# A change to a kernel

A Trainium2 kernel in raw Bass. Each change is traced through the code before it is run; then its result is given, and at the end why.

## The inputs

From the reference program:

~~~python
kernel_name = 'mk_xattn_ffn_d2_seqx_r8_fd53e4'
~~~

The reference program's inputs, by name, type and shape:

~~~text
x: float32 [4, 256, 256]
ctx_1024: float32 [4, 256, 128]
fside_BxSx2_0: float32 [4, 256, 2]
L0_xattn_in_proj_w: float32 [256, 128]
L0_xattn_conv_w: float32 [256, 1, 4]
L0_xattn_conv_b: float32 [256]
L0_xattn_x_proj_w: float32 [40, 256]
L0_xattn_dt_proj_w: float32 [256, 8]
L0_xattn_dt_proj_b: float32 [256]
L0_xattn_A_log: float32 [256, 16]
L0_xattn_D: float32 [256]
L0_ffn_w_gate: float32 [8, 256]
L0_ffn_w1: float32 [8, 704, 256]
L0_ffn_w2: float32 [8, 256, 704]
L0_ffn_w3: float32 [8, 704, 256]
L1_xattn_Wq: float32 [256, 256]
L1_xattn_Wkv: float32 [128, 512]
L1_xattn_Wout: float32 [256, 256]
L1_xattn_bout: float32 [256]
L1_ffn_ln_w: float32 [256]
L1_ffn_ln_b: float32 [256]
L1_ffn_W1: float32 [1024, 256]
L1_ffn_b1: float32 [1024]
L1_ffn_W2: float32 [256, 1024]
L1_ffn_b2: float32 [256]
~~~

## The kernel

This version passes the check below. Parts that the changes do not touch are left out, as marked.

~~~python
from contextlib import ExitStack
from functools import partial
import numpy as np
import concourse.bass as bass
from concourse import mybir
P = 128
B, L, H = 4, 256, 256
T = B * L
NT = T // P
CTX = 128
DI, NST, DTR, TAPS = 256, 16, 8, 4
ND = DI // P
PADL = L + TAPS - 1
E, I = 8, 704
# ... lines 15 to 17 left out
NHEAD, HD = 32, 8
HPU = 4
UNITS = B * NHEAD // HPU
HS = 32
# ... lines 22 to 28 left out
F32, BF16, F16 = mybir.dt.float32, mybir.dt.bfloat16, mybir.dt.float16
# ... lines 30 to 35 left out
def _columns(*sizes):
    at, out = 0, {}
    for name, n in sizes:
        out[name] = (at, at + n)
        at += n
    return out, at
# ... lines 42 to 48 left out
FILLED = 3
def need(eng, sem, value):
    if not isinstance(value, int) or value > 0:
        eng.wait_ge(sem, value)
def skewed(eng, count, stages, turn=2):
    late = max(s for s, _ in stages)
    first = late + late % 2 + turn
    loops = (count - first) // turn
    if loops < 2:
        loops = 0
    def peeled(r):
        for s, stage in stages:
            if 0 <= r - s < count:
                stage(r - s, (r - s) % turn)
    for r in range(first):
        peeled(r)
    if loops:
        with eng.Fori(0, loops) as v:
            for j in range(turn):
                for s, stage in stages:
# ... lines 69 to 74 stand in the diff
            if 0 <= r - late < count:
                stage(r - late)
def build(nc, x, ctx_t, mix, dt_proj, route, w13, w2, late, ffn_w1, ffn_w2, con, con16, bc_select, ident_b, out,
          upto=4):
    routed = nc.dram_tensor("routed_rows", (SLOT_TILES * P, H), F32, kind="Internal").ap()
    expert_out = nc.dram_tensor("expert_rows", (SLOT_TILES * P, H), F32, kind="Internal").ap()
    with ExitStack() as ctx:
        def sb(name, shape, dt=F32):
            return ctx.enter_context(nc.sbuf_tensor(name, shape, dt))
        def sem(name):
            return ctx.enter_context(nc.semaphore(name))
        ps = ctx.enter_context(nc.psum_tensor("ps", [P, 8, 512], F32))
        xa = sb("resid", [P, NT, H])
        zrow = sb("zeros", [P, H])
        xn = sb("normed", [P, NT, H])
        ctxt = sb("ctx_t", [P, T])
# ... lines 91 to 94 left out
        cons16 = sb("constants16", [P, 3 * P], F16)
# ... lines 96 to 114 left out
        w13h = weights[:, 0:E * W13E].bitcast(F16).rearrange("p (e m k n two) -> p e m k n two", e=E, m=2, k=2, two=2)
        chunks = weights[:, 0:E * W13E].rearrange("p (i n) -> p i n", n=SPLIT)
        chunks_h = weights[:, 0:E * W13E].bitcast(F16).rearrange("p (i n two) -> p i n two", n=SPLIT, two=2)
        NSPLIT = E * W13E // SPLIT
        w2s = weights[:, E * W13E:].rearrange("p (e j n) -> p e j n", e=E, j=KI)
        class Carve:
            def __init__(self, base, at=0):
                self.base, self.at = base, at
            def __call__(self, n, dt=F32):
                words = n if dt in (F32, I32, U32) else (n + 1) // 2
                got = self.base[:, self.at:self.at + words]
                self.at += words
                assert self.at <= self.base.shape[1], (self.at, self.base.shape)
# ... lines 128 to 132 left out
        ident16, before16, ones16 = (cons16[:, i * P:(i + 1) * P] for i in range(3))
# ... lines 134 to 148 left out
        c2.at = EARLY * W13E + 16 * P + T // 2 + 3 * ND * T
# ... lines 150 to 156 left out
        in_x, in_mix, in_misc, in_con, in_late, in_ffnw, out_done, zeroed = map(
            sem, ("in_x", "in_mix", "in_misc", "in_con", "in_late", "in_ffnw", "out_done", "zeroed"))
        in_w13, in_w13_next, in_w2, w_scaled, w_hi, w_lo_dve, w_lo_pool, w_placed, row_low = map(
            sem, ("in_w13", "in_w13_next", "in_w2", "w_scaled", "w_hi", "w_lo_dve", "w_lo_pool", "w_placed", "row_low"))
        in_ffn2 = sem("in_ffn2")
        ln_stats, ln_mv, ln_sd, ln_out, ln_chain = map(sem, ("ln_stats", "ln_mv", "ln_sd", "ln_out", "ln_chain"))
        dve_step, act_step = sem("dve_step"), sem("act_step")
        zero_pad, proj_mm, proj_copied, conv_done, u_done = map(
            sem, ("zero_pad", "proj_mm", "proj_copied", "conv_done", "u_done"))
        xproj_mm, bc_top, dtl_copied, dt_mm, sp_parts, bc_split, dt_ready, a_ready = map(
            sem, ("xproj_mm", "bc_top", "dtl_copied", "dt_mm", "sp_parts", "bc_split", "dt_ready", "a_ready"))
        b_mm, c_mm, c_copied, decay_done, drive_done, scan_done, prod_done, y_mm = map(
            sem, ("b_mm", "c_mm", "c_copied", "decay_done", "drive_done", "scan_done", "prod_done", "y_mm"))
        gate_done, gated, yt_mm, mixed = map(sem, ("gate_done", "gated", "yt_mm", "mixed"))
        xnt_mm, xnt_copied, logit_mm, picked, rank_mm, slots_ready, scattered = map(
            sem, ("xnt_mm", "xnt_copied", "logit_mm", "picked", "rank_mm", "slots_ready", "scattered"))
        wt_mm, wt_copied, wquant = map(sem, ("wt_mm", "wt_copied", "wquant"))
        row_in = [sem(f"row_in{i}") for i in range(2)]
        row_out = [sem(f"row_out{i}") for i in range(2)]
        row_mm, rowt_copied, up_mm, silu_done, h_done, ht_mm, ht_copied, down_mm, down_copied = map(
            sem, ("row_mm", "rowt_copied", "up_mm", "silu_done", "h_done", "ht_mm", "ht_copied", "down_mm",
                  "down_copied"))
        gathered = [sem(f"gathered{i}") for i in range(4)]
        combined = sem("combined")
        stack_zero, v_copied, roped, cast_hi, stacked, q_mm, rope_tab, sin_done = map(
            sem, ("stack_zero", "v_copied", "roped", "cast_hi", "stacked", "q_mm", "rope_tab", "sin_done"))
        k_mm, v_mm, k_saved, v_saved, k_roped, rope_step, sin_signed, stack_ones = map(
            sem, ("k_mm", "v_mm", "k_saved", "v_saved", "k_roped", "rope_step", "sin_signed", "stack_ones"))
        q_raw, pq_step, stacked_late, vst_zero = map(sem, ("q_raw", "pq_step", "stacked_late", "vst_zero"))
        y_saved = sem("y_saved")
# ... lines 187 to 194 stand in the diff
        o_rec, fq_chain, f2_chain, hq_ready = map(
            sem, ("o_rec", "fq_chain", "f2_chain", "hq_ready"))
        hq_mm, hq_copied, f1_mm, gelu_done, fq_done, ft_mm, ft_copied, f2_mm, f2_done = map(
            sem, ("hq_mm", "hq_copied", "f1_mm", "gelu_done", "fq_done", "ft_mm", "ft_copied", "f2_mm",
                  "f2_done"))
        c = Carve(work)
        rt = [c(NT * E) for _ in range(12)]
        rt_lut = c(NT * LUTN)
        mask16 = c(NT * E, F16)
        small = [c(NT) for _ in range(6)]
        cum = c(4 * E)
        texp = c((SLOT_TILES + 1) * E)
        xnt_at = c.at
        xnt = c(2 * T).rearrange("p (k t) -> p k t", k=2)
        fwq = c(2 * T, BF16)
        fw_scr = [c(64) for _ in range(4)]
        c = Carve(work, xnt_at)
        xg = [c(H) for _ in range(2)]
        xgt = [[c(2 * P, F16) for _ in range(2)] for _ in range(2)]
# ... lines 214 to 219 left out
        assert c.at <= xnt_at
# ... lines 221 to 225 left out
        rounded = [c(SPLIT, F16) for _ in range(5)]
# ... lines 227 to 230 left out
        assert PRE * NST == PRE_EARLY - PRE_FROM and PRE_TO <= (EARLY + 1) * W13E
        c = Carve(weights)
        gat = [[c(H) for _ in range(2)] for _ in range(4)]
        late_s = c(LATE_N)
        late_end = c.at
        qst = c(UNITS * 2 * P, F16).rearrange("p (u t r) -> p u t r", u=UNITS, t=2)
        kst = c(UNITS * 2 * P, F16).rearrange("p (u t r) -> p u t r", u=UNITS, t=2)
        vst = c(UNITS * 2 * P).rearrange("p (u t r) -> p u t r", u=UNITS, t=2)
        rope_b = c(NT * H)
        orec = [c(4 * 2 * HPU) for _ in range(2)]
        rope_at = c.at
        rope_a = c(NT * H)
        xnt3 = c(2 * T).rearrange("p (k t) -> p k t", k=2)
        c = Carve(weights, rope_at)
        ost = c(UNITS * L).rearrange("p (u q) -> p u q", u=UNITS)
        bias_parts = c(F + H, BF16)
# ... lines 247 to 254 stand in the diff
        attnt = xnt3
        c = Carve(weights, late_end)
        xb = c(NT * H, BF16).rearrange("p (t h) -> p t h", t=NT)
        hn = c(NT * H)
        hb = c(NT * H, BF16)
        hqb = c(NT * H, BF16)
        hqt = c(2 * T, BF16).rearrange("p (k t) -> p k t", k=2)
        qs = [c(NT * H // BLK) for _ in range(4)]
        f1 = [c(F, BF16) for _ in range(2)]
        g1 = [c(F, BF16) for _ in range(2)]
        gy = [c(F, BF16) for _ in range(2)]
        gq = [c(F, BF16) for _ in range(2)]
        gqt = [c(F, BF16).rearrange("p (k t) -> p k t", k=F // P) for _ in range(2)]
        fs = [[c(F // BLK) for _ in range(4)] for _ in range(2)]
        f2 = [c(H, BF16) for _ in range(2)]
        r4 = [c(H, BF16) for _ in range(2)]
# ... lines 271 to 273 left out
        bank16 = [ps[:, b, :].bitcast(F16) for b in range(8)]
# ... lines 275 to 279 left out
        def of_units(st, t):
            return st.rearrange("p (b g) t (j r) -> p b g t j r", b=B, r=HS)[:, t // 2, :, t % 2]
        @block.sync
        def _(sp):
# ... lines 284 to 292 left out
            if upto >= 2:
# ... lines 294 to 300 left out
                sp.dma_start(routed.rearrange("(i p) h -> p i h", p=P),
                             zrow[:].unsqueeze(1).broadcast_to([P, SLOT_TILES, H])).then_inc(zeroed, 16)
# ... lines 303 to 314 left out
                def load_rows(i, b):
                    need(sp, row_mm, i - 1)
                    sp.dma_start(xg[b], routed[bass.ds(i * P, P), :]).then_inc(row_in[b], 16)
                def store_rows(i, b):
                    sp.wait_ge(down_copied, i + 1)
                    sp.dma_start(expert_out[bass.ds(i * P, P), :], yrow[b]).then_inc(row_out[b], 16)
                skewed(sp, SLOT_TILES, [(0, load_rows), (3, store_rows)])
            if upto >= 3:
                sp.wait_ge(down_mm, SLOT_TILES)
                sp.dma_start(late_s, late).then_inc(in_late, 16)
# ... lines 325 to 328 left out
            else:
                with sp.Fori(0, NT) as t:
                    sp.wait_ge(f2_done, t + 1)
                    sp.dma_start(out[bass.ds(t * P, P), :], xa[:, bass.ds(t, 1), :].rearrange("p a h -> p (a h)")) \
# ... lines 333 to 335 left out
        def _(pool):
# ... lines 337 to 353 left out
            for t in range(NT):
                for s in range(2):
                    pool.indirect_dma_start(
                        routed, bass.IndirectOffsetOnAxis(ap=slots_i[:, s, t:t + 1].bitcast(U32), axis=0),
# ... lines 358 to 365 left out
            for t in range(NT):
# ... lines 367 to 369 left out
                cs = ang[:, 64 + t * 8:72 + t * 8].unsqueeze(1).broadcast_to([P, NHEAD, HD])
                sn = sin8[:, t * 8:t * 8 + 8].unsqueeze(1).broadcast_to([P, NHEAD, HD])
# ... lines 372 to 380 left out
            for t in range(NT):
                need(pool, combined, t - 3)
                for s in range(2):
                    pool.indirect_dma_start(
                        gat[t % 4][s], None, expert_out,
                        bass.IndirectOffsetOnAxis(ap=slots_i[:, s, t:t + 1].bitcast(U32), axis=0),
# ... lines 387 to 389 left out
            nc.gpsimd.memset(qst.rearrange("p u t r -> p (u t r)").bitcast(U32), 0).then_inc(stack_zero, 1)
            pool.wait_ge(vst_zero, 1)
            nc.gpsimd.memset(vst.rearrange("p u t (j r) -> p (u t j) r", r=HS)[:, :, 8:9], 1.0) \
              .then_inc(stack_zero, 1)
            pool.wait_ge(stack_zero, 2)
            def stack_q(t):
# ... lines 396 to 399 left out
                cs = ang[:, 64 + t * 8:72 + t * 8].unsqueeze(1).broadcast_to([P, NHEAD, HD])
                sn = sin8[:, t * 8:t * 8 + 8].unsqueeze(1).broadcast_to([P, NHEAD, HD])
# ... lines 402 to 407 left out
                dst = of_units(qst, t)
# ... lines 409 to 418 left out
            def copy_v(n, b):
                need(pool, pv_mm, n - 1)
                nc.gpsimd.tensor_copy(vu[b % 2], vst[:, bass.ds(n, 1)].rearrange("p a t r -> p (a t) r")) \
                  .then_inc(v_unit, 1)
                if isinstance(n, int) and n in (1, 3, 5):
# ... lines 424 to 426 left out
            skewed(pool, UNITS, [(0, copy_v)], turn=6)
            pool.wait_ge(ln_out, 3 * NT)
            nc.gpsimd.tensor_tensor(xa[:], xa[:], col(LATE, late_s, "bout").unsqueeze(1).broadcast_to([P, NT, H]),
# ... lines 430 to 445 left out
            def scale_f(t, b):
                pool.wait_ge(fy_done, t + 1)
                need(pool, ft_mm, t - 1)
                nc.gpsimd.tensor_tensor(gq[b].rearrange("p (n k) -> p n k", k=BLK),
                                        gy[b].rearrange("p (n k) -> p n k", k=BLK),
                                        fs[b][3].unsqueeze(2).broadcast_to([P, F // BLK, BLK]), ALU.mult) \
# ... lines 452 to 457 left out
            skewed(pool, NT, [(1, scale_f), (3, finish)])
        @block.tensor
        def _(pe):
            mm = nc.tensor.matmul
            pe.wait_ge(in_mix, 48)
            for d in range(ND):
                for h in range(2):
                    last = mm(ps[:, 2 * d + h, :], col(MIX, mixp, "in_proj", d * P, (d + 1) * P),
                              ctxt[:, h * 512:(h + 1) * 512], start=True, stop=True)
                last.then_inc(proj_mm, 1)
            for d in range(ND):
                pe.wait_ge(u_done, d + 1)
                for h in range(2):
                    uh = u[:, d, h * 512:(h + 1) * 512]
                    last = mm(ps[0:96 + DTR, 4 + h, :], col(MIX, mixp, "x_proj", d * (96 + DTR), (d + 1) * (96 + DTR)),
# ... lines 473 to 475 left out
            for d in range(ND):
                for h in range(2):
                    last = mm(ps[:, 2 * d + h, :], dtp[96:96 + DTR, d * P:(d + 1) * P],
# ... lines 479 to 484 left out
            def spread(k):
                n = k % NST
                need(pe, scan_done, k - 1)
                for h in range(2):
                    last = mm(driven(k)[:, h, :], sel[:, n * P:(n + 1) * P], bcst[:, h * 512:(h + 1) * 512],
# ... lines 490 to 492 left out
                for h in range(2):
                    last = mm(ps[:, 4 + h, :], sel[:, (NST + n) * P:(NST + n + 1) * P],
                              bcst[:, h * 512:(h + 1) * 512], start=True, stop=True)
                last.then_inc(c_mm, 1)
            def add_y(k):
# ... lines 498 to 501 left out
                for h in range(2):
                    last = mm(ps[:, 6 + h, :], ident, state[k % 4][:, h * 512:(h + 1) * 512],
# ... lines 504 to 507 left out
            for b in range(B):
                for h in range(2):
                    for d in range(ND):
                        last = nc.tensor.transpose(ps[:, b, h * H + d * P:h * H + (d + 1) * P],
                                                   mixed_y[d][:, b * L + h * P:b * L + (h + 1) * P], ident)
# ... lines 513 to 515 left out
            def transpose_normed(dst_banks, seen, halves=(0, 1)):
                for half in halves:
                    pe.wait_ge(ln_out, seen - (NT // 2 if half == 0 else 0))
                    for k in range(2):
                        for t in range(4):
                            last = nc.tensor.transpose(ps[:, dst_banks + 2 * k + half, t * P:(t + 1) * P],
                                                       xn[:, half * 4 + t, k * P:(k + 1) * P], ident)
# ... lines 523 to 525 left out
            for t in range(NT):
                pe.wait_ge(xnt_copied, 2 + t // 4 * 2)
                for k in range(2):
                    last = mm(ps[:, 0, t * E:(t + 1) * E], xnt[:, k, t * P:(t + 1) * P],
                              col(ROUTE, routep, "w_gate", k * E, (k + 1) * E),
                              start=(t == 0 and k == 0), stop=(t == NT - 1 and k == 1), skip_group_check=True)
            last.then_inc(logit_mm, 1)
            pe.wait_ge(picked, 1)
            mm(ps[:, 1, 0:NT * E], before16, mask16, start=True, stop=False, skip_group_check=True)
            for t in range(NT - 1):
                after = NT - 1 - t
                mm(ps[:, 1, (t + 1) * E:NT * E], ones16,
                   mask16[:, t * E:(t + 1) * E].unsqueeze(1).broadcast_to([P, after, E]),
                   start=False, stop=(t == NT - 2), skip_group_check=True)
            for t in range(NT):
                last = mm(ps[:, 2, 0:E], ones16, mask16[:, t * E:(t + 1) * E], start=(t == 0), stop=(t == NT - 1))
# ... lines 542 to 551 left out
            def project_ctx(g, bank, first, done):
                for t in range(2 * g, 2 * g + 2):
                    last = mm(ps[:, bank, (t % 2) * H:(t % 2 + 1) * H], ctxt[:, t * P:(t + 1) * P],
                              col(ROUTE, routep, "wkv", first, first + H), start=True, stop=True)
# ... lines 556 to 569 left out
            def expert_of(i):
                return pe.value_load(tile_expert[0:1, bass.ds(i, 1)], min_val=0, max_val=E - 1)
            def turn_rows(i, b):
                pe.wait_ge(row_in[b], (i // 2) * 16 + 16 if isinstance(i, int) else (i - b) * 8 + 16)
# ... lines 574 to 577 left out
            def up(i, b):
# ... lines 579 to 581 left out
                parts = ((0, 0), (0, 1), (1, 0))
                for m in range(2):
                    for k in range(2):
                        for n, (px, pw) in enumerate(parts):
                            for h in range(2):
                                last = mm(ps[:, 2 * m + h, 0:IC], xgt[b][px][:, k * P:(k + 1) * P],
                                          w13h[:, bass.ds(e, 1), m, k, h * IC:(h + 1) * IC, pw]
                                          .rearrange("p a n -> p (a n)"), start=(k == 0 and n == 0),
                                          stop=(k == 1 and n == len(parts) - 1))
# ... lines 591 to 600 left out
            def down(i, b):
# ... lines 602 to 604 left out
                for j in range(KI):
                    w = min(P, I - j * P)
                    last = mm(ps[:, 7, 0:H], ht[b][0:w, j, :],
                              w2s[0:w, bass.ds(e, 1), j, :].rearrange("p a n -> p (a n)"),
                              start=(j == 0), stop=(j == KI - 1))
                last.then_inc(down_mm, 1)
            skewed(pe, SLOT_TILES, [(2, turn_h), (0, turn_rows), (1, up), (2, down)])
            if upto < 3:
                return
            pe.wait_ge(in_late, 16)
            pe.wait_ge(down_copied, SLOT_TILES)
            def project_q(g):
                pe.wait_ge(xnt_copied, 6 + g // 2 * 2)
                for t in range(2 * g, 2 * g + 2):
                    for k in range(2):
                        last = mm(ps[:, 4 + g, (t % 2) * H:(t % 2 + 1) * H], xnt3[:, k, t * P:(t + 1) * P],
                                  col(LATE, late_s, "wq", k * H, (k + 1) * H), start=(k == 0), stop=(k == 1))
                last.then_inc(q_mm, 1)
            transpose_normed(0, 3 * NT, (0,))
            project_q(0)
            transpose_normed(0, 3 * NT, (1,))
            for g in range(1, NT // 2):
                project_q(g)
# ... lines 628 to 673 stand in the diff
                need(pe, o_copied, n)
                for t in range(2):
                    for j in range(HPU):
                        last = mm(ps[j * HS:(j + 1) * HS, 7, 0:L], vu[b % 2][:, t, j * HS:(j + 1) * HS],
# ... lines 678 to 688 stand in the diff
                need(pe, o_norm, 2 * g + k - 1)
                for w in range(4):
                    for t in range(2):
                        last = nc.tensor.transpose(ps[:, 2 * k + w // 2, (w % 2 * 2 + t) * P:(w % 2 * 2 + t + 1) * P],
                                                   ost[:, g * 8 + 4 * k + w, t * P:(t + 1) * P], ident)
                last.then_inc(ot_mm, 1)
            def turn_attn(g):
                pe.wait_ge(o_norm, 2 * g + 2)
                need(pe, at_copied, g - 1)
                for k in range(2):
                    for t in range(2):
                        last = nc.tensor.transpose(
                            ps[:, 4 + g % 2, (2 * k + t) * P:(2 * k + t + 1) * P],
                            attn[:, t, g * 8 + 4 * k:g * 8 + 4 * k + 4, :].rearrange("p u r -> p (u r)"), ident)
                last.then_inc(at_mm, 1)
            def project(g):
                pe.wait_ge(at_copied, g + 1)
                need(pe, attn_done, 2 * (g - 1))
                for t in range(2):
                    for k in range(2):
                        last = mm(ps[:, 6 + g % 2, t * H:(t + 1) * H], attnt[:, k, (2 * g + t) * P:(2 * g + t + 1) * P],
# ... lines 710 to 721 left out
            def turn_half(half):
                pe.wait_ge(hq_ready, half + 1)
                for k in range(2):
                    for t in range(4):
                        at = (4 * half + t) * H + k * P
                        last = nc.tensor.transpose(bankb[4 + 2 * half + k][:, t * P:(t + 1) * P], hqb[:, at:at + P],
                                                   identb[:])
                last.then_inc(hq_mm, 1)
            def bias(out, a, b):
                mm(out, thirty_second[0:96, :], bias_parts[0:96, a:b], start=True, stop=False)
# ... lines 732 to 735 left out
            def widen(t, b):
                if isinstance(t, int) and t == 2:
                    turn_half(1)
                if isinstance(t, int) and t == 4:
                    pe.wait_ge(hq_copied, 2)
                need(pe, f_rounded, t - 1)
                for h in range(2):
                    bias(ps[:, 2 * b + h, :], h * 512, (h + 1) * 512)
                    for k in range(2):
                        last = mm(ps[:, 2 * b + h, :], hqt[:, k, bass.ds(t * P, P)], w1q[:, k, h * 512:(h + 1) * 512],
                                  start=False, stop=(k == 1))
                last.then_inc(f1_mm, 1)
            def turn_f(t, b):
                pe.wait_ge(fq_done, t + 1)
                if isinstance(t, int) and t < 2:
# ... lines 751 to 756 left out
            def narrow(t, b):
# ... lines 758 to 760 left out
                for j in range(F // P):
                    last = mm(ps[:, 6 + b, 0:H], gqt[b][:, j, :], w2q[:, j, :], start=False, stop=(j == F // P - 1))
                last.then_inc(f2_mm, 1)
            skewed(pe, NT, [(0, widen), (3, narrow), (2, turn_f)])
        @block.scalar
        def _(act):
            A = nc.scalar.activation
            ln_tiles = [0]
            def deviation(first=0, last=NT):
                ln_tiles[0] += last - first
                act.wait_ge(ln_mv, ln_tiles[0])
                A(sd[:, first:last], mv[:, first:last, 1], ACT.Sqrt, bias=eps_t).then_inc(ln_sd, 1)
            eps_t = EPS
            deviation()
            for d in range(ND):
                act.wait_ge(proj_mm, d + 1)
                for h in range(2):
                    A(xpad[:, d, 2 * h:2 * h + 2, TAPS - 1:], ps[:, 2 * d + h, :].rearrange("p (b l) -> p b l", b=2),
                      ACT.Copy).then_inc(proj_copied, 1)
# ... lines 780 to 783 left out
            A(dtl[96:96 + DTR, :], ps[96:96 + DTR, 4:6, :], ACT.Copy).then_inc(dtl_copied, 1)
            act.wait_ge(zero_pad, 2)
            A(bcst[0:96, :], ps[0:96, 4:6, :], ACT.Copy).then_inc(bc_top, 1)
            A(acoef, col(MIX, mixp, "a_log"), ACT.Exp).then_inc(act_step, 1)
            act.wait_ge(act_step, 1)
            A(acoef, acoef, ACT.Copy, scale=-1.0).then_inc(a_ready, 1)
# ... lines 790 to 808 left out
            def copy_c(k):
                act.wait_ge(c_mm, k + 1)
                need(act, prod_done, k - 1)
                A(crow[k % 2], ps[:, 4:6, :], ACT.Copy).then_inc(c_copied, 1)
            def prescale(k):
                if k == 0:
                    act.wait_ge(in_w13, 16 * EARLY)
                if k % ND == 0:
                    words = weights[:, k // ND * PRE + PRE_FROM:(k // ND + 1) * PRE + PRE_FROM]
                    A(words, words, ACT.Copy, scale=WSCALE).then_inc(w_scaled, 1)
# ... lines 819 to 823 left out
            def round_w(i):
# ... lines 825 to 831 left out
                A(rounded[i % 5], chunks[:, i, :], ACT.Copy, scale=1.0 if i in SPLIT_POOL else WSCALE) \
                    .then_inc(w_hi, 1)
            def place_w(first, last):
                for i in range(first, last):
# ... lines 836 to 839 left out
                    A(chunks_h[:, i, :, 0], rounded[i % 5], ACT.Copy).then_inc(w_placed, 1)
# ... lines 841 to 845 left out
            def copy_normed(dst, bank, seen, steps=range(4)):
                for i in steps:
                    half, k = i // 2, i % 2
                    act.wait_ge(xnt_mm, seen + i + 1)
                    A(dst[:, k, half * 512:(half + 1) * 512], ps[:, bank + 2 * k + half, :], ACT.Copy) \
# ... lines 851 to 855 left out
            A(weights[:, PRE_EARLY:PRE_TO], weights[:, PRE_EARLY:PRE_TO], ACT.Copy, scale=WSCALE) \
                .then_inc(w_scaled, 1)
            place_w(8, 12)
            for m, dst in enumerate((w1q, w2q)):
                for q in range(2):
                    act.wait_ge(wt_mm, 2 * m + q + 1)
                    if m == 0:
                        A(w1q[:, q, :], bankb[4 + q], ACT.Copy).then_inc(wt_copied, 1)
                    else:
                        A(w2q[:, :, q * P:(q + 1) * P], bankb[4 + q].rearrange("p (t r) -> p t r", r=P),
                          ACT.Copy).then_inc(wt_copied, 1)
# ... lines 867 to 870 left out
            for g in range(NT // 2):
                act.wait_ge(v_mm, g + 1)
                A(vraw[:, 2 * g:2 * g + 2, :], ps[:, VB[g], :], ACT.Copy).then_inc(v_saved, 1)
            act.wait_ge(scattered, 32 * NT)
            for g in range(NT // 2):
                act.wait_ge(k_mm, g + 1)
                A(xn[:, 2 * g:2 * g + 2, :], ps[:, KB[g], :], ACT.Copy).then_inc(k_saved, 1)
            act.wait_ge(slots_ready, 1)
            act.wait_ge(logit_mm, 1)
            def copy_rows(i, b):
                act.wait_ge(row_mm, i + 1)
                need(act, up_mm, 2 * i - 2)
                A(xgt[b][0], ps[:, 6, 0:2 * P], ACT.Copy).then_inc(rowt_copied, 1)
                if isinstance(i, int) and i == 0:
# ... lines 885 to 891 left out
            def copy_ht(i, b):
                act.wait_ge(ht_mm, 2 * i + 1)
                need(act, down_mm, i - 1)
                A(ht[b][:, 0:3, :], ps[:, 4, 0:3 * P], ACT.Copy).then_inc(ht_copied, 1)
                act.wait_ge(ht_mm, 2 * i + 2)
                A(ht[b][:, 3:5, :], ps[:, 5, 0:2 * P], ACT.Copy)
                A(ht[b][0:I - 5 * P, 5, :], ps[0:I - 5 * P, 5, 2 * P:3 * P], ACT.Copy).then_inc(ht_copied, 1)
            skewed(act, SLOT_TILES, [(2, copy_ht), (0, copy_rows), (1, silus)])
            if upto < 3:
                return
            def cast_tile(st, src, second, t):
                dst = of_units(st, t)
                src = src.rearrange("p (g j r) -> p g j r", g=8, r=HD)
                A(dst[:, :, :, 0:8], src, ACT.Copy).then_inc(cast_hi, 1)
                A(dst[:, :, :, second:second + 8], src, ACT.Copy).then_inc(cast_hi, 1)
            act.wait_ge(down_mm, SLOT_TILES)
            A(vst.rearrange("p u t r -> p (u t) r"), ident.unsqueeze(1).broadcast_to([P, 2 * UNITS, P]), ACT.Copy,
# ... lines 909 to 911 left out
            for t in range(NT):
                cast_tile(kst, xn[:, t, :], 8, t)
            def stack_v(first, last):
                for t in range(first, last):
                    A(of_units(vst, t)[:, :, :, 0:HD], vraw[:, t, :].rearrange("p (g j r) -> p g j r", g=8, r=HD),
                      ACT.Copy).then_inc(v_copied, 1)
            def save_q(g):
                act.wait_ge(q_mm, g + 1)
                A(rope_a[:, 2 * g * H:2 * (g + 1) * H], ps[:, 4 + g, :], ACT.Copy).then_inc(q_raw, 1)
            act.wait_ge(vst_zero, 1)
            act.wait_ge(v_saved, NT // 2)
            stack_v(0, NT)
            for half in range(2):
                deviation(half * NT // 2, (half + 1) * NT // 2)
                copy_normed(xnt3, 0, 4, (2 * half, 2 * half + 1))
            act.wait_ge(stack_zero, 1)
            for t in range(QD):
                act.wait_ge(roped, t + 1)
                cast_tile(qst, rope_a[:, t * H:(t + 1) * H], 16, t)
                if t == 0:
                    save_q(1)
# ... lines 933 to 956 stand in the diff
                    .then_inc(at_copied, 1)
            if upto < 4:
                return
            deviation(0, NT // 2)
            deviation(0, NT // 2)
            def copy_half(half):
                act.wait_ge(hq_mm, half + 1)
                for k in range(2):
                    last = A(hqt[:, k, half * 512:(half + 1) * 512], bankb[4 + 2 * half + k][:, 0:512], ACT.Copy)
                last.then_inc(hq_copied, 1)
            copy_half(0)
            deviation(NT // 2, NT)
            deviation(NT // 2, NT)
            def round_f(t, b):
                act.wait_ge(f1_mm, t + 1)
                need(act, gelu_done, t - 1)
                A(f1[b], ps[:, 2 * b:2 * b + 2, :], ACT.Copy).then_inc(f_rounded, 1)
            def gelus(t, b):
# ... lines 975 to 977 left out
                if isinstance(t, int) and t == 1:
                    copy_half(1)
            def copy_f(t, b):
                act.wait_ge(ft_mm, t + 1)
                need(act, f2_mm, t - 1)
                A(gqt[b].rearrange("p k t -> p (k t)"), bankb[4 + b], ACT.Copy).then_inc(ft_copied, 1)
            def round_f2(t, b):
                act.wait_ge(f2_mm, t + 1)
                need(act, f2_done, t - 1)
                A(f2[b], ps[:, 6 + b, 0:H], ACT.Copy).then_inc(f2_rounded, 1)
            skewed(act, NT, [(0, round_f), (0, gelus), (2, copy_f), (3, round_f2)])
        @block.vector
        def _(dve):
# ... lines 991 to 1005 left out
            def ln_scale(tiles):
                dve.wait_ge(ln_sd, rounds[0])
                at = slice(tiles[0], tiles[-1] + 1)
                link(v.reciprocal(rs[:, at], sd[:, at]))
            def ln_apply(src, dst, tiles=range(NT), sums_too=False):
# ... lines 1011 to 1015 left out
                if sums_too:
                    for i, t in enumerate(tiles):
                        dve.wait_ge(ln_out, outs[0] - len(tiles) + i + 1)
                        ln_sums(dst, t)
            def ln_apply_affine(src, between, dst, weight, bias, tiles):
# ... lines 1021 to 1025 left out
                for i, t in enumerate(tiles):
# ... lines 1027 to 1035 left out
            for d in range(ND):
# ... lines 1037 to 1039 left out
                link(v.tensor_scalar(acc, xpad[:, d, :, 0:L], w[0], None, ALU.mult))
                for k in range(1, TAPS - 1):
                    link(v.scalar_tensor_tensor(out=acc, in0=xpad[:, d, :, k:k + L], scalar=w[k], in1=acc,
# ... lines 1043 to 1052 left out
            for d in range(ND):
                acc = sp_exp[:, d]
                for i, ((_, shift), sq) in enumerate(zip(LOG1P, sp_squares)):
# ... lines 1056 to 1117 left out
            def mx_quant(dst, src, y, scr, nb):
# ... lines 1119 to 1122 left out
                link(v.tensor_tensor(blocks(y), blocks(src), inv.unsqueeze(2).broadcast_to([P, nb, BLK]), ALU.mult))
                link(v.tensor_scalar(y, y, MAGIC, -MAGIC, ALU.add, ALU.add))
                return v.scalar_tensor_tensor(out=blocks(dst), in0=blocks(y), scalar=127.0,
                                              in1=sc.unsqueeze(2).broadcast_to([P, nb, BLK]), op0=ALU.min,
# ... lines 1127 to 1137 left out
            def over(a):
                return a.unsqueeze(2).broadcast_to([P, NT, E])
# ... lines 1140 to 1156 left out
            link(v.tensor_tensor(lt, col(CON, cons, "lut_key").unsqueeze(1).broadcast_to([P, NT, LUTN]),
                                 k2_.unsqueeze(2).broadcast_to([P, NT, LUTN]), ALU.is_equal))
            link(v.tensor_tensor(lt, lt, col(CON, cons, "lut").unsqueeze(1).broadcast_to([P, NT, LUTN]), ALU.mult))
# ... lines 1160 to 1170 left out
            link(v.scalar_tensor_tensor(out=v3(pe_), in0=before.unsqueeze(1).broadcast_to([P, NT, E]),
                                        scalar=float(P), in1=v3(ps[:, 1, 0:NT * E]), op0=ALU.mult, op1=ALU.add))
            for s, oh in enumerate((oh1, oh2)):
# ... lines 1174 to 1177 left out
            link(v.tensor_tensor(tx, col(CON, cons, "tile_index").unsqueeze(2).broadcast_to([P, SLOT_TILES + 1, E]),
                                 upto_.unsqueeze(1).broadcast_to([P, SLOT_TILES + 1, E]), ALU.is_ge))
# ... lines 1180 to 1198 left out
            def rest_of_rows(i, b):
# ... lines 1200 to 1202 left out
                if isinstance(i, int) and i == 0:
# ... lines 1204 to 1206 left out
            def copy_down(i, b):
                dve.wait_ge(down_mm, i + 1)
                need(dve, row_out[b], (i // 2) * 16 if isinstance(i, int) else (i - b) * 8)
                v.tensor_scalar(yrow[b], ps[:, 7, 0:H], 1.0 / WSCALE, None, ALU.mult).then_inc(down_copied, 1)
            skewed(dve, SLOT_TILES, [(0, rest_of_rows), (1, gate_h), (2, copy_down)])
            if upto >= 3:
                dve.wait_ge(down_mm, SLOT_TILES)
                link(v.memset(kst.rearrange("p u t r -> p (u t r)").bitcast(U32), 0))
                v.memset(kst.rearrange("p u t (j r) -> p (u t j) r", r=HS)[:, :, 24:25], -1.0).then_inc(stack_ones, 1)
            def low_halves(st, src, t, seen, low):
                dst = of_units(st, t)
# ... lines 1218 to 1220 left out
            for t in range(NT):
# ... lines 1222 to 1226 left out
                if upto >= 3:
                    low_halves(kst, xn[:, t, :], t, 2 * t + 2, 16)
# ... lines 1229 to 1240 left out
            for t in range(QD + 1):
                if t < QD:
# ... lines 1243 to 1246 left out
                    cs = ang[:, 64 + t * 8:72 + t * 8].unsqueeze(1).broadcast_to([P, NHEAD, HD])
                    sn = sin8[:, t * 8:t * 8 + 8].unsqueeze(1).broadcast_to([P, NHEAD, HD])
                    v.tensor_tensor(a, src, cs, ALU.mult)
                    v.tensor_tensor(b[:, :, 0::2], src[:, :, 1::2], sn[:, :, 0::2], ALU.mult)
                    link(v.tensor_tensor(b[:, :, 1::2], src[:, :, 0::2], sn[:, :, 1::2], ALU.mult))
                    v.tensor_tensor(a, a, b, ALU.add).then_inc(roped, 1)
                if t:
                    low_halves(qst, rope_a[:, (t - 1) * H:t * H], t - 1, 2 * NT + 2 * t, 8)
            def maxima(n, b, half):
                dve.wait_ge(mx_mm, 2 * n + (half + 1))
                rows = qst[:, bass.ds(n, 1)].rearrange("p a t (j r) -> p j (a t) r", r=HS)
                v.tensor_reduce(rows[:, 2 * half:2 * half + 2, :, 24],
                                ps[:, 2 * half:2 * half + 2, :].rearrange("p j (t k) -> p j t k", t=2),
                                AX.X, ALU.max).then_inc(mx_done, 1)
            def copy_o(n, b):
                dve.wait_ge(pv_mm, n + 1)
# ... lines 1263 to 1269 stand in the diff
                r = orec[k].rearrange("p (u t j) -> p u t j", t=2, j=HPU)
                for t in range(2):
                    v.reciprocal(r[:, :, t, :], o[:, :, t, :, HD]).then_inc(o_rec, 1)
                for t in range(2):
                    dve.wait_ge(o_rec, 2 * (2 * g + k) + t + 1)
                    last = v.tensor_tensor(
                        attn[:, t, g * 8 + 4 * k:g * 8 + 4 * k + 4, :].rearrange("p u (j r) -> p (u j) r", r=HD),
                        o[:, :, t, :, 0:HD], r[:, :, t, :].unsqueeze(3).broadcast_to([P, 4, HPU, HD]), ALU.mult)
                last.then_inc(o_norm, 1)
            for g in range(B):
                for k in range(2):
                    norm_o(g, k)
            dve.wait_ge(bout_added, 1)
            def add_attn(t):
                dve.wait_ge(wo_mm, t // 2 + 1)
                v.tensor_tensor(xa[:, t, :], xa[:, t, :], ps[:, 6 + t // 2 % 2, (t % 2) * H:(t % 2 + 1) * H],
# ... lines 1286 to 1295 left out
            for half in range(2):
                tiles = range(half * NT // 2, (half + 1) * NT // 2)
                early = 2 if half else 0
# ... lines 1299 to 1304 left out
                if half == 0:
# ... lines 1306 to 1308 left out
                if half == 0:
# ... lines 1310 to 1312 left out
                cols = slice(half * NT // 2 * H, (half + 1) * NT // 2 * H)
                blks = slice(half * NT // 2 * H // BLK, (half + 1) * NT // 2 * H // BLK)
                mx_quant(hqb[:, cols], hb[:, cols], hn.bitcast(BF16)[:, cols], [q[:, blks] for q in qs],
                         NT // 2 * H // BLK).then_inc(hq_ready, 1)
            def quant_f(t, b):
# ... lines 1318 to 1324 left out
                def wide(a):
                    return a.unsqueeze(2).broadcast_to([P, F // BLK, BLK])
# ... lines 1327 to 1337 left out
            skewed(dve, NT, [(1, quant_f)])
def kernel(x, ctx_1024, fside_BxSx2_0, L0_xattn_in_proj_w, L0_xattn_conv_w, L0_xattn_conv_b, L0_xattn_x_proj_w,
# ... lines 1340 to 1348 left out
    def every(a):
        return np.broadcast_to(np.asarray(a).reshape(1, -1), (P, np.asarray(a).size))
# ... lines 1351 to 1362 left out
    before = np.triu(np.ones((P, P)), 1)
# ... lines 1364 to 1369 left out
    select = np.broadcast_to((k % 32 == j) & (k < 96), (P, 32, P)).reshape(P, 32 * P)
    given = {
# ... lines 1372 to 1380 left out
        "late": np.concatenate([rows(L1_xattn_Wq, 2), rows(L1_xattn_Wout, 2),
# ... lines 1382 to 1398 left out
    return r.results[0]["out_x"].reshape(B, L, H)
~~~

## The check

Each version is built for the chip and then run in the instruction-level simulator with its race detector on. The run must end, and the outputs must be finite and agree with the reference within bounds. A version can fail by a data race, a semaphore race, a deadlock, NaN or inf, wrong values, a read of memory that it has not written, or a refusal by the build. The simulator fills memory that was never written with NaN and refuses most reads of bytes that still belong to an earlier tile. The race detector takes semaphore waits and drains, with what follows from them, as order. Queue order serves between TensorE's matmuls and transposes, except in the row-tile case below; on another engine it does not order a compute instruction's write after an earlier compute instruction's read, whatever the distance. It also counts as data races, when nothing orders them, two engines on one PSUM bank and 32-partition quadrant, reads included; two matmuls from different row tiles of one tiling mode into one bank and quadrant; and two Pool instructions in which different Q7 cores both read or both write the same 16 partitions, the cores being counted from each operand's start partition. A wait on an engine's compute instruction covers its earlier compute instructions. Most reads of SBUF or PSUM bytes last written under another tensor's name are refused, padding included.

## Change 1, to the kernel above

~~~diff
--- before.py
+++ after.py
@@ -69,6 +69,16 @@
                     stage(v * turn + (first + j - s), (first + j - s) % turn)
     for r in range(first + turn * loops, count + late):
         peeled(r)
+def rounds_of(eng, count, late, step, turn, peel):
+    loops = (count - peel) // turn
+    for r in range(peel):
+        step(r, r % turn)
+    if loops:
+        with eng.Fori(0, loops) as v:
+            for j in range(turn):
+                step(v * turn + (peel + j), (peel + j) % turn)
+    for r in range(peel + loops * turn, count + late):
+        step(r, r % turn)
 def unrolled(count, stages):
     for r in range(count + max(late for late, _ in stages)):
         for late, stage in stages:
@@ -187,8 +197,8 @@
         sp_exped, sp_squared = sem("sp_exped"), sem("sp_squared")
         bout_added, bias_step, bias_split, f_rounded, fy_done, f2_rounded = map(
             sem, ("bout_added", "bias_step", "bias_split", "f_rounded", "fy_done", "f2_rounded"))
-        t1_mm, t1_copied, mx_mm, mx_done, t2_mm, t2_copied, s_mm, exp_done, v_unit = map(
-            sem, ("t1_mm", "t1_copied", "mx_mm", "mx_done", "t2_mm", "t2_copied", "s_mm", "exp_done",
+        t1_mm, t1_copied, mx_mm, mx_done, s_mm, exp_done, v_unit = map(
+            sem, ("t1_mm", "t1_copied", "mx_mm", "mx_done", "s_mm", "exp_done",
                   "v_unit"))
         pv_mm, o_copied, ot_mm, o_norm, at_mm, at_copied, wo_mm, attn_done = map(
             sem, ("pv_mm", "o_copied", "ot_mm", "o_norm", "at_mm", "at_copied", "wo_mm", "attn_done"))
@@ -247,8 +257,8 @@
         bias_rem = c(F + H)
         thirty_second = c(P, BF16)
         c = Carve(work)
-        qkt = [c(4 * P, F16) for _ in range(4)]
-        q2t = [c(2 * P, F16) for _ in range(2)]
+        TURN = 6
+        qkt = [c(6 * P, F16) for _ in range(TURN)]
         pexp = [c(HPU * 2 * L) for _ in range(2)]
         vu = [c(2 * P).rearrange("p (t r) -> p t r", t=2) for _ in range(2)]
         attn = rope_b.rearrange("p (t u r) -> p t u r", t=2, u=UNITS)
@@ -628,46 +638,30 @@
             pe.wait_ge(stacked, NT + QD)
             pe.wait_ge(q_raw, (NT - QD) // 2)
             pe.wait_ge(stack_ones, 1)
-            def turn_qk(n, b):
-                need(pe, t2_copied, n - 2)
-                need(pe, t1_copied, n)
-                for a, st in enumerate((qst, kst)):
-                    for t in range(2):
-                        last = mm(ps[:, 6, (2 * a + t) * P:(2 * a + t + 1) * P],
-                                  st[:, bass.ds(n, 1), t, :].rearrange("p a r -> p (a r)"), ident16,
-                                  start=(a + t == 0), stop=(a + t == 3), skip_group_check=True)
+            def live(r, lag):
+                return not isinstance(r, int) or 0 <= r - lag < UNITS
+            def turn_heads(r):
+                if isinstance(r, int):
+                    need(pe, t1_copied, r)
+                    if live(r, 3):
+                        pe.wait_ge(mx_done, 2 * (r - 3) + 2)
+                parts = []
+                if live(r, 3):
+                    parts += [(qst, r - 3, 4 + t, t) for t in range(2)]
+                if live(r, 0):
+                    parts += [(st, r, 2 * a + t, t) for a, st in enumerate((qst, kst)) for t in range(2)]
+                for st, n, at, t in parts:
+                    last = nc.tensor.transpose(bank16[6][:, at * P:(at + 1) * P],
+                                               st[:, bass.ds(n, 1), t, :].rearrange("p a r -> p (a r)"), ident16)
                 last.then_inc(t1_mm, 1)
-            def row_scores(n, b, half):
-                pe.wait_ge(t1_copied, n + 1)
-                need(pe, mx_done, 2 * n + half - 1)
-                for t in range(2):
-                    for j in (2 * half, 2 * half + 1):
-                        r = slice(j * HS, (j + 1) * HS)
-                        last = mm(ps[:, j, t * L:(t + 1) * L], qkt[b][r, t * P:(t + 1) * P], qkt[b][r, 2 * P:4 * P],
-                                  start=(t == 0), stop=(t == 1), skip_group_check=True)
-                last.then_inc(mx_mm, 1)
-            def turn_q(n, b):
-                pe.wait_ge(mx_done, 2 * n + 2)
-                pe.wait_ge(t1_copied, n + 3 if not isinstance(n, int) else min(n + 3, UNITS))
-                need(pe, t2_copied, n)
-                for t in range(2):
-                    last = mm(ps[:, 6, t * P:(t + 1) * P], qst[:, bass.ds(n, 1), t, :].rearrange("p a r -> p (a r)"),
-                              ident16, start=(t == 0), stop=(t == 1), skip_group_check=True)
-                last.then_inc(t2_mm, 1)
-            def key_scores(n, b, heads):
-                pe.wait_ge(t2_copied, n + 1)
-                for j in heads:
-                    need(pe, exp_done, HPU * n + (j - 1))
-                    r = slice(j * HS, (j + 1) * HS)
-                    for t in range(2):
-                        last = mm(ps[:, 4 + j % 2, t * L:(t + 1) * L], qkt[b][r, (2 + t) * P:(3 + t) * P],
-                                  q2t[b % 2][r, :], start=(t == 0), stop=(t == 1), skip_group_check=True)
-                    last.then_inc(s_mm, 1)
-            def fill_array(n, b):
-                if isinstance(n, int) and n < FILLED:
-                    for _ in range(3):
-                        mm(ps[:, 7, :], ident16, ident16.unsqueeze(1).broadcast_to([P, 4, P]), start=True, stop=True,
-                           skip_group_check=True)
+            def row_score(b, j, t):
+                r = slice(j * HS, (j + 1) * HS)
+                return mm(ps[:, j, t * L:(t + 1) * L], qkt[b][r, t * P:(t + 1) * P], qkt[b][r, 2 * P:4 * P],
+                          start=(t == 0), stop=(t == 1), skip_group_check=True)
+            def key_score(b, j, t):
+                r = slice(j * HS, (j + 1) * HS)
+                return mm(ps[:, 4 + j % 2, t * L:(t + 1) * L], qkt[b][r, (2 + t) * P:(3 + t) * P],
+                          qkt[(b + 3) % TURN][r, 4 * P:6 * P], start=(t == 0), stop=(t == 1), skip_group_check=True)
             def weigh_v(n, b):
                 pe.wait_ge(exp_done, HPU * n + HPU)
                 pe.wait_ge(v_unit, n + 1)
@@ -678,11 +672,70 @@
                                   pexp[b % 2][:, (j * 2 + t) * L:(j * 2 + t + 1) * L], start=(t == 0), stop=(t == 1),
                                   skip_group_check=True)
                 last.then_inc(pv_mm, 1)
-            skewed(pe, UNITS, [(0, fill_array), (3, turn_q), (1, partial(row_scores, half=0)),
-                               (4, partial(key_scores, heads=(2,))), (1, fill_array), (1, partial(row_scores, half=1)),
-                               (4, partial(key_scores, heads=(3,))), (0, turn_qk), (2, fill_array),
-                               (3, partial(key_scores, heads=(0,))), (5, weigh_v),
-                               (3, partial(key_scores, heads=(1,)))], turn=4)
+            def fill_array(r):
+                if isinstance(r, int) and (r < FILLED or r >= UNITS + 2):
+                    if r > FILLED:
+                        pe.wait_ge(mx_done, 2 * UNITS)
+                    for _ in range(3):
+                        mm(ps[:, 7 if r < FILLED else 0, :], ident16, ident16.unsqueeze(1).broadcast_to([P, 4, P]), start=True, stop=True,
+                           skip_group_check=True)
+            def first_scores(r, b):
+                n = r - 4
+                if live(r, 4):
+                    pe.wait_ge(t1_copied, r)
+                    need(pe, exp_done, HPU * n - 1)
+                if live(r, 2):
+                    pe.wait_ge(t1_copied, r - 1)
+                    need(pe, mx_done, 2 * (r - 2))
+                for t in range(2):
+                    if live(r, 2):
+                        row_score((b - 2) % TURN, 2, t)
+                    if live(r, 4):
+                        k0 = key_score((b - 4) % TURN, 0, t)
+                    if live(r, 2):
+                        r1 = row_score((b - 2) % TURN, 3, t)
+                if live(r, 4):
+                    k0.then_inc(s_mm, 1)
+                if live(r, 2):
+                    r1.then_inc(mx_mm, 1)
+                if live(r, 4):
+                    need(pe, exp_done, HPU * n)
+                    if live(r, 3):
+                        pe.wait_ge(mx_done, 2 * (r - 3) + 2)
+                    for t in range(2):
+                        last = key_score((b - 4) % TURN, 1, t)
+                    last.then_inc(s_mm, 1)
+            def later_scores(r, b):
+                n = r - 4
+                if live(r, 4):
+                    pe.wait_ge(exp_done, HPU * n + 2)
+                if live(r, 1):
+                    pe.wait_ge(t1_copied, r)
+                    need(pe, mx_done, 2 * (r - 1) - 1)
+                for t in range(2):
+                    if live(r, 4):
+                        k2 = key_score((b - 4) % TURN, 2, t)
+                    if live(r, 1):
+                        row_score((b - 1) % TURN, 0, t)
+                    if live(r, 4):
+                        k3 = key_score((b - 4) % TURN, 3, t)
+                    if live(r, 1):
+                        r0 = row_score((b - 1) % TURN, 1, t)
+                if live(r, 4):
+                    k2.then_inc(s_mm, 1)
+                    k3.then_inc(s_mm, 1)
+                if live(r, 1):
+                    r0.then_inc(mx_mm, 1)
+            def attend(r, b):
+                fill_array(r)
+                first_scores(r, b)
+                if live(r, 3) or live(r, 0):
+                    turn_heads(r)
+                fill_array(r)
+                later_scores(r, b)
+                if live(r, 5):
+                    weigh_v(r - 5, (b - 5) % TURN)
+            rounds_of(pe, UNITS, 5, attend, TURN, 2 * TURN)
             pe.wait_ge(o_copied, UNITS)
             pe.wait_ge(mx_done, 2 * UNITS)
             def turn_o(g, k):
@@ -933,24 +986,29 @@
             save_q(2)
             save_q(3)
             act.wait_ge(v_copied, NT)
-            def copy_q2(n, b):
-                act.wait_ge(t2_mm, n + 1)
-                need(act, s_mm, HPU * (n - 1))
-                A(q2t[b % 2], ps[:, 6, 0:2 * P], ACT.Copy).then_inc(t2_copied, 1)
+            def live(r, lag):
+                return not isinstance(r, int) or 0 <= r - lag < UNITS
             def exps(n, b, heads):
                 need(act, pv_mm, n - 1)
                 for j in heads:
                     act.wait_ge(s_mm, HPU * n + (j + 1))
                     A(pexp[b % 2][:, 2 * j * L:2 * (j + 1) * L], ps[:, 4 + j % 2, :], ACT.Exp,
                       scale=float(1.0 / np.sqrt(HD))).then_inc(exp_done, 1)
-            def copy_qk(n, b):
-                act.wait_ge(t1_mm, n + 1)
-                if not isinstance(n, int) or n > 3:
-                    act.wait_ge(mx_mm, 2 * (n - 3))
-                    act.wait_ge(s_mm, HPU * (n - 3))
-                A(qkt[b], ps[:, 6, :], ACT.Copy).then_inc(t1_copied, 1)
-            skewed(act, UNITS, [(4, partial(exps, heads=(0, 1))), (3, copy_q2), (4, partial(exps, heads=(2, 3))),
-                                (0, copy_qk)], turn=4)
+            def copy_heads(r, b):
+                act.wait_ge(t1_mm, r + 1)
+                if not isinstance(r, int) or r >= TURN:
+                    act.wait_ge(mx_mm, 2 * (r - 5))
+                    act.wait_ge(s_mm, HPU * (r - 5))
+                first, last = (0 if live(r, 0) else 4 * P), (6 * P if live(r, 3) else 4 * P)
+                A(qkt[b][:, first:last], bank16[6][:, first:last], ACT.Copy).then_inc(t1_copied, 1)
+            def attend(r, b):
+                if live(r, 4):
+                    exps(r - 4, (b - 4) % TURN, (0, 1))
+                if live(r, 3) or live(r, 0):
+                    copy_heads(r, b)
+                if live(r, 4):
+                    exps(r - 4, (b - 4) % TURN, (2, 3))
+            rounds_of(act, UNITS, 5, attend, TURN, 2 * TURN)
             for g in range(B):
                 act.wait_ge(at_mm, g + 1)
                 A(attnt[:, :, g * L:(g + 1) * L], ps[:, 4 + g % 2, :].rearrange("p (k t) -> p k t", k=2), ACT.Copy) \
@@ -1263,7 +1321,7 @@
                 v.tensor_copy(ost[:, bass.ds(n, 1), :].rearrange("p a q -> p (a q)"), ps[:, 7, 0:L]) \
                     .then_inc(o_copied, 1)
             dve.wait_ge(stack_zero, 1)
-            skewed(dve, UNITS, [(6, copy_o), (1, partial(maxima, half=0)), (1, partial(maxima, half=1))], turn=4)
+            skewed(dve, UNITS, [(6, copy_o), (2, partial(maxima, half=1)), (1, partial(maxima, half=0))], turn=4)
             def norm_o(g, k):
                 dve.wait_ge(ot_mm, 2 * g + k + 1)
                 o = ps[:, 2 * k:2 * k + 2, :].rearrange("p a (u t j r) -> p (a u) t j r", t=2, u=2, r=HS)
~~~

### Trace

1. Hunks in order.
 - `rounds_of` is new: peeled rounds, a Fori of `turn` rounds, a tail.
 - `t2_mm` and `t2_copied` are dropped.
 - `qkt` goes from 4 slots of 4P f16 plus `q2t` to `TURN = 6` slots of 6P f16, moving `pexp` and `vu` up in `work`.
 - The PE helpers become `turn_heads`, `row_score`, `key_score`, on banks 0-6.
 - PE gains `first_scores`, `later_scores`, `attend`; `fill_array` is rewritten (banks 7 and 0).
 - ACT gains `copy_heads` and its own `attend`.
 - DVE reorders `maxima` to half 1 at lag 2, half 0 at lag 1.

2. Round arithmetic. UNITS = 4*32/4 = 32. With `peel` = 12, loops = (32-12)//6 = 3: peeled r = 0..11, loop r = 12..29, tail r = 30..36. Inside the loop b = (12+j)%6 = j, which equals r%6. `live` returns True for a register r; at r = 12..29 every lag 0..5 gives a unit in 7..29, so True is right. PE and ACT use the same split.

3. Space and address shift. `qkt` plus `q2t` took 4*256 + 2*128 = 1280 words; now 6*384 = 2304 words, 4 KiB more per partition. With `pexp` 2*2048 and `vu` 2*256, the printed carve reaches 6912 words. The width of `work` is left out, so the total cannot be formed. Which older `work` data lies under the moved `vu` (words 6400-6911) is also left out. Both remain residual risk only.

4. Legality of `nc.tensor.transpose(bank16[6][:, at * P:(at + 1) * P], ...)`. Input, `ident16` and output are all F16. Does 2-byte output into PSUM land properly? The Trainium skill's PSUM page says 2-byte transposes write pairs as 4-byte words and each lands at its address when pairs are aligned with unit step. Each run here starts at a multiple of 128 f16 and has even length, so it does. `at` reaches 5, so the end is 768 f16 = 1536 bytes, inside one bank. ACT reads f16 from PSUM, a read at element alignment. The output is not accumulated anywhere.

5. Does `copy_heads` read only written bytes? At r = 0..2 PE writes at = 0..3 and ACT copies 0:4P. At r = 3..31 both handle 0:6P. At r = 32..34 PE writes at = 4,5 and ACT copies 4P:6P. The two `live` conditions match. Increments: r = 0..34 give `t1_mm` = `t1_copied` = 35.

6. Bank 6 reuse. `turn_heads(r)` must follow copy r-1. For int r: `need(pe, t1_copied, r)`. For a register r the function has no wait; does anything cover it? In the loop, `first_scores` runs just before and holds `pe.wait_ge(t1_copied, r)` and `pe.wait_ge(mx_done, 2 * (r - 3) + 2)`, since live(r,4) and live(r,3) are true. At r = 12: `t1_copied` >= 12 and `mx_done` >= 20, i.e. unit 9's both maxima. That supplies column 24 of qst before its second transpose.

7. Row maxima order. PE: r=1 later gives unit 0 half 0 (`mx_mm` 1); r=2 first gives unit 0 half 1 (2), then later gives unit 1 half 0 (3); r=3 first gives 4. DVE in skewed round 2 runs `maxima(0, half=1)`, then `maxima(1, half=0)`, so `mx_done` numbers agree with 2n+half+1. Bank reuse: half 1 of unit r-2 needs unit r-3's half 1, count 2(r-3)+2 = 2(r-2), as written. Half 0 of unit r-1 needs unit r-2's half 0, count 2(r-2)+1 = 2(r-1)-1, as written.
 The DVE write into qst unit n follows `mx_mm`, which follows unit n's first transpose on PE. The first transpose therefore sees the old zero and the second sees the maximum.

8. qkt slots. Unit n's q,k are in slot n%6; its second q is in slot (n+3)%6 at 4P:6P, written in round n+3. `key_score((b - 4) % TURN, ...)` reads `qkt[(b + 3) % TURN]` relative to the unit, the same slot. It needs `t1_copied` >= n+4 = r, which is waited. At r = 35, unit 31: 35, the final total, so satisfiable.
 Overwrite in round r: the slot's earlier unit is r-6, needing `mx_mm` 2(r-5) and `s_mm` 4(r-5), as `copy_heads` waits. The old second q there belongs to unit r-9, covered too. At r = 6: 2 and 4, unit 0 complete. At r = 34 only 4P:6P is rewritten, covered likewise.

9. Row tiles in one bank. Heads 0 and 2 share bank 4, heads 1 and 3 bank 5, from different row tiles, so queue order is not enough. Head 0 of n after head 2 of n-1: `need(pe, exp_done, HPU * n - 1)` = 4(n-1)+3, and that exp waited on `s_mm`. Head 1 after head 3 of n-1: `need(pe, exp_done, HPU * n)`. Heads 2 and 3: `pe.wait_ge(exp_done, HPU * n + 2)`, heads 0 and 1 done. These also cover the ACT reads. Row scores put row tile j only into bank j, so interleaving key and row scores never pairs two row tiles in one bank.
 Accumulation: each bank has t=0 with start, then t=1 without start on other columns, whose bits are clear, so it overwrites.

10. Increments placed late, such as `k0.then_inc(s_mm, 1)`: k0 is the t=1 matmul of head 0, and r1 the last of the row pair. The tensor engine page states that matmuls complete in program order, so each covers its earlier ones. `s_mm` per unit runs heads 0, 1, 2, 3, matching the ACT waits 4n+j+1.

11. `pexp` and `vu`. `pexp[b % 2]` with b = (r-4)%6 has parity n; PE reads with (r-5)%6, parity of its unit. `need(act, pv_mm, n - 1)` covers the reader of unit n-2. Pool's turn of 6 preserves parity for `vu`, with its own `pv_mm` wait.

12. Fillers. At r = 0..2 they use bank 7, before `weigh_v(0)` at r = 5. At r = 34..36 they use bank 0 under `pe.wait_ge(mx_done, 2 * UNITS)`. Can 64 be reached before round 34? Unit 31's half 1 is issued at r = 33, so yes, and no DVE read of bank 0 remains. Bank 7, which `copy_o` is reading, is avoided there.

13. Deadlock walk, middle round r = 20. PE first: `t1_copied` 20 is copy 19, in ACT's round 19 ahead of exps of unit 15 heads 2,3; those need scores issued in PE round 19. PE head 1 needs `exp_done` 64, unit 15 complete, also ACT round 19. ACT round 20 exps unit 16 needs `pv_mm` 15, i.e. `weigh_v(14)` in PE round 19. Then copy 20 needs `t1_mm` 21, issued after head 1. PE's later waits 66, already ahead of the copy in ACT's queue. DVE's `copy_o(13)` in round 19 needs `pv_mm` 14, from PE round 18. `weigh_v(15)` needs `o_copied` 15, i.e. `copy_o(14)` in DVE round 20; that needs `pv_mm` 15 and precedes DVE's waits on new scores. No cycle.

14. After the loop, banks 0-3 wait on `mx_done` 64 and `o_copied` 32. Bank 6 in `project` waits on `at_copied`, queued on ACT after copy 34.

15. Weighing: no fault appears in the printed lines. The riskiest new access is the register-r transpose into bank 6, which relies on waits in `first_scores`; `pe.wait_ge(t1_copied, r)` closes it. The width of `work` and old data under the moved `vu` are unseen. The forecast is a pass.

Verdict before the run: it passes the check (chance of passing: 84 in 100).

### Result

The version passed the check. It also gave the right result on a Trainium2 chip.

## Why change 1 passed

A near version failed with a data race:

~~~text
PsumBankConflict: PSUM bank conflict (core 0): DVE READ(ps) and the earlier PE WRITE(ps) both use PSUM bank 0, partitions 0-31, and nothing orders them: the earlier instruction is PE instruction #1260 and engine DVE is only synchronized with PE instructions through #1246.
Prior Instruction I-2668 :  PE Matmult out=[dt.float32@ps_set:[[4096, 128], [1, 512]]] in=[dt.float16@constants16_set:[[384, 128], [0, 4], [1, 128]], dt.float16@constants16_set:[[384, 128], [1, 128]]] start_tensor_calc=True stop_tensor_calc=True tile_size=(128, 128) tile_position=(0, 0) 
[cut]
~~~

From that version to this one:

~~~diff
--- before.py
+++ after.py
@@ -642,8 +642,10 @@
                 return not isinstance(r, int) or 0 <= r - lag < UNITS
             def turn_heads(r):
-                need(pe, t1_copied, r)
+                if isinstance(r, int):
+                    need(pe, t1_copied, r)
+                    if live(r, 3):
+                        pe.wait_ge(mx_done, 2 * (r - 3) + 2)
                 parts = []
                 if live(r, 3):
-                    pe.wait_ge(mx_done, 2 * (r - 3) + 2)
                     parts += [(qst, r - 3, 4 + t, t) for t in range(2)]
                 if live(r, 0):
@@ -672,7 +674,9 @@
                 last.then_inc(pv_mm, 1)
             def fill_array(r):
-                if isinstance(r, int) and (r < FILLED or r >= UNITS):
+                if isinstance(r, int) and (r < FILLED or r >= UNITS + 2):
+                    if r > FILLED:
+                        pe.wait_ge(mx_done, 2 * UNITS)
                     for _ in range(3):
-                        mm(ps[:, 0, :], ident16, ident16.unsqueeze(1).broadcast_to([P, 4, P]), start=True, stop=True,
+                        mm(ps[:, 7 if r < FILLED else 0, :], ident16, ident16.unsqueeze(1).broadcast_to([P, 4, P]), start=True, stop=True,
                            skip_group_check=True)
             def first_scores(r, b):
@@ -697,4 +701,6 @@
                 if live(r, 4):
                     need(pe, exp_done, HPU * n)
+                    if live(r, 3):
+                        pe.wait_ge(mx_done, 2 * (r - 3) + 2)
                     for t in range(2):
                         last = key_score((b - 4) % TURN, 1, t)
~~~

The easiest break is the dummy matmuls of `fill_array`, which write a whole bank on all four quadrants. Bank 0 also receives head 0's row scores, which DVE reads in `maxima`.

In the near version the fillers wrote `ps[:, 0, :]` for `r < FILLED or r >= UNITS`. `later_scores(1, ...)` issues unit 0's half 0 scores, and PE then reaches the filler of round 2 with no wait for DVE's read. Rounds 32 and 33 repeat this after units 30 and 31. The message names bank 0, a PE filler (`ident16` by broadcast `ident16`) and a DVE read that nothing orders. Which round is meant is not named; round 2 is likely.

The passing version writes bank 7 in rounds 0-2, before the first `weigh_v` in round 5. It starts the tail fillers at round 34, behind `pe.wait_ge(mx_done, 2 * UNITS)`. Later DVE reads of bank 0, in `norm_o`, wait on `ot_mm`.

The deciding rule, in the message and in the Trainium skill's PSUM page, is that two engines on one bank and quadrant need an order, whatever the address. The moved `mx_done` waits in `turn_heads` and `first_scores` do not bear on this pair.

The trace in hindsight. Step 12 decided it: it placed the early fillers in bank 7 before round 5 and the late ones behind `mx_done` 64. Step 12 is false in one phrase, "no DVE read of bank 0 remains": `norm_o` with k = 0 reads `ps[:, 2 * k:2 * k + 2, :]`, banks 0 and 1. Those reads wait on `ot_mm`, queued on PE after the fillers, so the conclusion stands. Step 3 rested on left-out lines, the width of `work` and the old data under `vu`. The build and the simulator run settle the fit and show no race there; the chip run gave the right result.

To carry over. When a rewritten PE schedule includes dummy matmuls into PSUM, list for each round the bank they write and the other engine's last read of that bank, and find the wait between the two.
